# A change to a kernel

A Trainium2 kernel in raw Bass. Each change is traced through the code before it is run; then its result is given, and at the end why.

## The inputs

From the reference program:

~~~python
kernel_name = 'mk_gnn_ffn_d1_gnn_r8_753b46'
~~~

The reference program's inputs, by name, type and shape:

~~~text
x: float32 [6250, 256]
src: int32 [200000]
dst: int32 [200000]
L0_gnn_W_l: float32 [256, 256]
L0_gnn_b_l: float32 [256]
L0_gnn_W_r: float32 [256, 256]
L0_gnn_ln_gamma: float32 [256]
L0_gnn_ln_beta: float32 [256]
L0_ffn_gate_w: float32 [256, 8]
L0_ffn_gate_b: float32 [8]
L0_ffn_w1: float32 [8, 256, 1024]
L0_ffn_b1: float32 [8, 1024]
L0_ffn_w2: float32 [8, 1024, 256]
L0_ffn_b2: float32 [8, 256]
~~~

## The kernel

This version passes the check below. Parts that the changes do not touch are left out, as marked.

~~~python
from contextlib import ExitStack
import concourse.bass as bass
from concourse import mybir
F32 = mybir.dt.float32
I32 = mybir.dt.int32
F16 = mybir.dt.float16
ALU = mybir.AluOpType
ACT = mybir.ActivationFunctionType
AX = mybir.AxisListType
P = 128
N, D = 6250, 256
E = 200000
X, F = 8, 1024
CAP = -(-5 * N // (4 * X))
EPS = 1e-5
NT = -(-N // P)
# ... lines 17 to 19 left out
ROW = D + 4
PROB, TOKEN, RSTD, NMR = D, D + 1, D + 2, D + 3
NOBODY = 1 << 20
G = 8
PAIRS = (NT - 1) // (2 * G)
assert NT == PAIRS * 2 * G + 1
T = 14
assert T % 2 == 0
COLS = 6
BLOCK = P * COLS
SLOTS = 4
RUNS = -(-E // (BLOCK * SLOTS))
HALVES_T = 2 * T
PAD_RUNS = RUNS + HALVES_T
PADDED = PAD_RUNS * SLOTS * BLOCK
# ... lines 35 to 38 left out
CT = -(-E // (P * P))
NC = CT * P
GD = 8
NG = T * P // GD
TG = P // GD
# ... lines 44 to 49 stand in the diff
SCALE = 4096.0
GROW = 2 * D + 2
TOK_TILES = -(-CAP // P)
TOK_LAST = CAP - (TOK_TILES - 1) * P
# ... lines 54 to 58 left out
class Own:
    def __init__(self, eng, sem):
        self.eng, self.sem, self.n, self.off, self.per = eng, sem, 0, None, None
    def __call__(self, ins):
        ins.then_inc(self.sem, 1)
        self.n += 1
        return ins
    def wait(self):
        self.eng.wait_ge(self.sem, self.n if self.off is None else self.off + self.n)
    def wait_apart(self, passed):
        self.wait()
        self.eng.sem_inc(passed, 1)
# ... lines 71 to 75 left out
def groups(eng, body, own=None, per=0):
# ... lines 77 to 84 left out
class Ranges:
    def __init__(self, eng, name, count, highest):
        self.eng, self.highest = eng, highest
        self.regs = [eng.alloc_register(f"{name}{k}") for k in range(2 * count)]
    def load(self, row, first):
        self.eng.load(self.regs, row[0:1, bass.ds(first * 2, len(self.regs))])
    def __getitem__(self, k):
# ... lines 92 to 97 stand in the diff
def gnn_moe(nc, x, src, dst, w_l, b_l, w_r, gamma, beta, gate_w, gate_b, w1, b1, w2, b2, out):
    ctx = ExitStack()
    with ctx:
        def sb(name, shape, dt=F32):
            return ctx.enter_context(nc.sbuf_tensor(name, shape, dt))
        def ps(name, shape):
            return ctx.enter_context(nc.psum_tensor(name, shape, F32))
        def sem(name):
            return ctx.enter_context(nc.semaphore(name))
        xn_table = nc.dram_tensor("xn_table", (N, 2 * D), F16).ap()
        slot_table = nc.dram_tensor("slot_table", (X * CAP, ROW), F32).ap()
        src_table = nc.dram_tensor("src_table", (PADDED,), I32).ap()
# ... lines 110 to 120 stand in the diff
        sums_flat = sb("sums", [P, (NT + 1) * CNT])
        sums_from_one = sums_flat[:, :].rearrange("p (t d) -> p t d", t=NT + 1)
        sums = sums_from_one[:, 1:NT + 1, :]
        gath_flat = sb("gath", [P, SLOTS * COLS * GROW // 2])
        gath = gath_flat[:, :].bitcast(F16).rearrange("p (s k d) -> p s k d", s=SLOTS, k=COLS)
        chunk_ranges = gath_flat[:, 0:2 * NC].rearrange("p (q w t) -> p w t q", w=2, q=P)
        reached = gath_flat[:, 2 * NC:3 * NC]
        res_stage = gath_flat[:, 0:2 * G * D].rearrange("p (b g d) -> p b g d", b=2, g=G)
        stage_flat = sb("stage", [P, 2 * G * ROW])
# ... lines 130 to 138 stand in the diff
        ones16 = sb("ones16", [P, 2], F16)
        zeros16 = sb("zeros16", [P, P], F16)
        group_base = sb("group_base", [P, NG])
        group_edges = sb("group_edges", [P, 2, ROUNDS])
        group_span = sb("group_span", [P, 2, ROUNDS])
# ... lines 144 to 149 stand in the diff
        lane = sb("lane", [P, P])
        tile_base = sb("tile_base", [P, NT])
        w_l_gamma = sb("w_l_gamma", [P, DK * D + D])
        w_l_sb = w_l_gamma[:, 0:DK * D].rearrange("p (k d) -> p k d", k=DK)
# ... lines 154 to 161 left out
        src_ix = sb("src_ix", [P, SLOTS, COLS], I32)
        dst_ix = sb("dst_ix", [P, SLOTS, COLS], I32)
# ... lines 164 to 188 left out
        picked, score, descend, before, place = (route(k) for k in range(5))
# ... lines 190 to 213 left out
        pG = ps("pG", [P, 512])
        pD = pR[0]
        pH = [ps(f"pH{b}", [P, 512]) for b in range(2)]
        x_in, consts_in, b1_in, table_filled = (sem(s) for s in (
            "x_in", "consts_in", "b1_in", "table_filled"))
        pe_passed, dve_passed = sem("pe_passed"), sem("dve_passed")
        pool_consts = sem("pool_consts")
        pool_step = sem("pool_step")
        dve_step = sem("dve_step")
        high_ready, pieces_ready = sem("high_ready"), sem("pieces_ready")
        xn_ready, xn_stored, stage_free, xs_ready, transposed0, xT_sb0, r_ps0, r_sb0, r_biased, b1T_ps, b1T_sb = (
            sem(s) for s in ("xn_ready", "xn_stored", "stage_free", "xs_ready", "transposed0", "xT_sb0", "r_ps0",
                             "r_sb0", "r_biased", "b1T_ps", "b1T_sb"))
        pads_set, padded, chunks_in, spans_found, spans_stored, spans_in, pairs_found, pairs_stored, pairs_in = (
            sem(s) for s in ("pads_set", "padded", "chunks_in", "spans_found", "spans_stored", "spans_in", "pairs_found",
# ... lines 229 to 238 stand in the diff
        gathered = [sem(f"gathered{s}") for s in range(SLOTS)]
        slot_claimed, block_done, onehot_ready, rel_ready, sum_ps, sum_added = (sem(s) for s in (
            "slot_claimed", "block_done", "onehot_ready", "rel_ready", "sum_ps", "sum_added"))
        sums_ready, mean_ready, xT_ps2, xT_sb2, f_ps, f_sb, g_sb, x1_ready, x1_stored, x2_ready, gT_ps, gT_sb, gate_ps, gate_sb = (
            sem(s) for s in ("sums_ready", "mean_ready", "xT_ps2", "xT_sb2", "f_ps", "f_sb", "g_sb", "x1_ready", "x1_stored",
                             "x2_ready", "gT_ps", "gT_sb", "gate_ps", "gate_sb"))
        shifted, exped, picked_ready, counts_ps, slots_ready, dispatched = (sem(s) for s in (
            "shifted", "exped", "picked_ready", "counts_ps", "slots_ready", "dispatched"))
        weights_in = [sem(f"weights_in{b}") for b in range(2)]
        rows_in = [sem(f"rows_in{b}") for b in range(2)]
        in_normed, inT_ps, inT_sb, hid_ps, hid_sb, y_ps, y_taken, y_ready = (sem(s) for s in (
            "in_normed", "inT_ps", "inT_sb", "hid_ps", "hid_sb", "y_ps", "y_taken", "y_ready"))
        b1_set = sem("b1_set")
        scattered = [sem(f"scattered{b}") for b in range(2)]
        scatter_claimed, final_free, tail_cleared = (sem(s) for s in ("scatter_claimed", "final_free", "tail_cleared"))
# ... lines 254 to 256 left out
        def _(sp):
# ... lines 258 to 262 left out
            for w, at in enumerate((src_table, dst_table)):
                sp.dma_start(at[E:PADDED].rearrange("(p n) -> p n", p=PAD_P), pad_ix[:, w, :]).then_inc(padded, 16)
            sp.wait_ge(padded, 64)
            for at, of in ((dst_chunks, dst_table), (src_chunks, src_table)):
                sp.dma_start(at.bitcast(I32).rearrange("p (t e) -> p t e", t=CT),
                             of[0:NC * P].rearrange("(t p e) -> p t e", t=CT, p=P)).then_inc(chunks_in, 16)
# ... lines 269 to 277 left out
            sp.dma_start(gath_flat[:, 0:2 * NC], chunk_table.rearrange("(a c) -> a c", a=1).to_broadcast([P, 2 * NC])
                         ).then_inc(spans_in, 16)
            sp.wait_ge(pairs_found, 1)
            sp.dma_start(pair_table.rearrange("(r p c) -> p r c", r=ROUNDS, p=GP), pair_span[0:GP, :, :]
# ... lines 282 to 287 stand in the diff
                    sp.dma_start(xn_table[bass.ds(t0 * P, G * P), :].rearrange("(t p) d -> p t d", p=P),
                                 pieces[:, bass.ds(t0, G), :]).then_inc(xn_stored, 16)
                else:
                    sp.dma_start(xn_table[t0 * P:N, :], pieces[0:LAST, t0, :]).then_inc(xn_stored, 16)
                sp.wait_ge(transposed0, t0 + nt)
                sp.sem_inc(stage_free, 1)
                sp.wait_ge(r_biased, t0 + nt)
                sp.dma_start(rows_table[:, bass.ds(t0, nt), :], rows[:, bass.ds(t0, nt), 0:D]).then_inc(rows_spilled, 16)
                sp.wait_ge(res_biased, t0 + nt)
                sp.dma_start(res_table[:, bass.ds(t0, nt), :], res_stage[:, b, 0:nt, :]).then_inc(res_spilled, 16)
# ... lines 298 to 303 stand in the diff
            with sp.Fori(0, all_runs) as k:
                for s in range(SLOTS):
                    sp.wait_ge(block_done, k * SLOTS + s + 1)
                    for at, of in ((src_ix, src_table), (dst_ix, dst_table)):
# ... lines 308 to 313 stand in the diff
                    sp.dma_start(out[bass.ds(t0 * P, G * P), :].rearrange("(t p) d -> p t d", p=P),
                                 rows[:, bass.ds(t0, G), 0:D]).then_inc(x1_stored, 16)
                else:
                    sp.dma_start(out[t0 * P:N, :], rows[0:LAST, t0, 0:D]).then_inc(x1_stored, 16)
# ... lines 318 to 323 left out
            def load_rows(e, b):
                first = e * CAP
# ... lines 326 to 329 left out
                sp.dma_start(slot_rows[b][0:TOK_LAST, TOK_TILES - 1, :],
                             slot_table[bass.ds(first + full, TOK_LAST), :]).then_inc(rows_in[b], 16)
# ... lines 332 to 346 left out
        def _(pool):
# ... lines 348 to 374 left out
            nc.gpsimd.memset(fill[:, TOKEN:TOKEN + 1].bitcast(I32), NOBODY).then_inc(fill_ready, 1)
            def biases(t0, nt, b, g):
                pool.wait_ge(xs_ready, g + 1)
                v = rows[:, bass.ds(t0, nt), 0:D]
                nc.gpsimd.tensor_tensor(v, v, beta_sb[:, :].unsqueeze(1).to_broadcast([P, nt, D]),
                                        ALU.add).then_inc(r_biased, nt)
                pool.wait_ge(r_sb0, t0 + nt + 2)
                v = res_stage[:, b, 0:nt, :]
                nc.gpsimd.tensor_tensor(v, v, b_l_sb[:, :].unsqueeze(1).to_broadcast([P, nt, D]),
                                        ALU.add).then_inc(res_biased, nt)
# ... lines 385 to 387 left out
            for s in range(SLOTS):
                nc.gpsimd.memset(gath[:, s, :, 2 * D:2 * D + 1], 1.0).then_inc(fill_ready, 1)
            pool.wait_ge(xn_stored, 16 * (2 * PAIRS + 1))
            pool.wait_ge(ranges_ready, 1)
            all_runs = pool.value_load(meta[0:1, 2:3], min_val=1, max_val=PAD_RUNS)
            with pool.Fori(0, all_runs) as k:
                for s in range(SLOTS):
                    pool.wait_ge(index_in[s], k * 32 + 32)
                    pool.sem_inc(slot_claimed, 1)
                    for c in range(COLS):
# ... lines 398 to 403 stand in the diff
                n = P if t < NT - 1 else LAST
                nc.gpsimd.indirect_dma_start(
                    slot_table, bass.IndirectOffsetOnAxis(ap=slot_ix[0:n, t:t + 1], axis=0), rows[0:n, t, :], None,
                    bounds_check=X * CAP - 1, oob_is_err=False).then_inc(dispatched, 16)
            pool.wait_ge(x1_stored, 16 * (2 * PAIRS + 1))
            with pool.Fori(0, X // 2) as i:
                for b in range(2):
                    for m in range(TOK_TILES):
# ... lines 412 to 415 left out
                        pool.sem_inc(scatter_claimed, 1)
# ... lines 417 to 420 left out
                        pool.sem_inc(final_free, 1)
        @block.tensor
        def _(pe):
            def transpose_rows(at, of, n, ready, at_rows=P):
                for k in range(DK):
                    last = nc.tensor.transpose(at[:, k * P:k * P + n], of[0:n, k * P:(k + 1) * P], ident[0:n, 0:n])
                return last.then_inc(ready, 1)
            def linear(at, of, w, ready):
                for k in range(DK):
                    last = nc.tensor.matmul(at[:, 0:D], of[:, k * P:(k + 1) * P], w[:, k, :],
                                            start=(k == 0), stop=(k == DK - 1))
                return last.then_inc(ready, 1)
            pe.wait_ge(pool_consts, 10)
            pe.wait_ge(b1_in, 16)
            nc.tensor.transpose(pG[:, 0:X * FK], b1_rows[:, :], ident[0:X * FK, 0:X * FK]).then_inc(b1T_ps, 1)
# ... lines 436 to 451 left out
            for q in range(COL_COPIES):
                if q >= 2:
                    pe.wait_ge(cols_sb, q - 1)
                elif q == 0:
                    pe.wait_ge(xT_sb0, NT + 2)
                for k in range(4 * q, min(4 * q + 4, 2 * CT)):
# ... lines 458 to 465 stand in the diff
            pe.wait_ge(empty_counts, 1)
            first_run = pe.value_load(meta[0:1, 0:1], min_val=0, max_val=RUNS - 1)
            more_runs = pe.value_load(meta[0:1, 1:2], min_val=1, max_val=RUNS)
            group_pairs = Ranges(pe, "pe_pairs", TG // 2, NC // 2)
            block_tiles = Ranges(pe, "pe_tiles", SLOTS, NT)
            def count_group(g, q):
                c = q % 2
# ... lines 473 to 499 stand in the diff
                        nc.tensor.matmul(pS[:, 0:CNT], onehot[:, c, :], gath[:, s, c, D:D + CNT],
                                         start=(c == 0), stop=False)
                        last = nc.tensor.matmul(pS[:, 0:D], onehot[:, c, :], gath[:, s, c, 0:D],
                                                start=False, stop=(c == COLS - 1))
                    last.then_inc(sum_ps, 1)
                nc.tensor.matmul(pT[0][:, 0:1], zeros16[:, :], ones16[:, 0:1], start=True, stop=True
                                 ).then_inc(block_done, 1)
            nc.tensor.matmul(pS[:, 0:CNT], zeros16[:, :], lane16[:, 0:CNT], start=True, stop=True).then_inc(sum_ps, 1)
            with pe.Fori(0, T // 2) as i:
                for tb in range(2):
                    for u in range(TG // 2):
                        g = i * (2 * TG) + tb * TG + 2 * u
                        k = i * 4 + tb * 2 + u // SLOTS
                        if u % SLOTS == 0:
                            group_pairs.load(pair_row, g)
                            block_tiles.load(range_row, run_of(nc, first_run, k) * SLOTS)
                        count_group(g, 2 * u)
                        count_group(g + 1, 2 * u + 1)
                        if u == 0:
# ... lines 519 to 525 stand in the diff
            sum_sources(1, range(NT))
# ... lines 527 to 533 stand in the diff
                    if j < nt:
                        pe.wait_ge(xT_sb2, t0 + j + 1)
                        if j < 2:
                            pe.wait_ge(gT_sb, t0 + 2)
                        pe.wait_ge(mean_ready, t0 + j + 1)
                        transpose_rows(pT[j % 2], stage[:, b, j, 0:D], P, xT_ps2)
                    if j > 0:
                        pe.wait_ge(xT_sb2, t0 + j + 2)
                        pe.wait_ge(f_sb, t0 + j)
                        linear(pR[(j - 1) % 2], xT[:, (j - 1) % 2, :], w_l_sb, f_ps)
                for j in range(nt + 1):
# ... lines 545 to 548 left out
                    if j > 0:
# ... lines 550 to 552 left out
                        for k in range(DK):
                            last = nc.tensor.matmul(pG[:, (j - 1) * X:j * X], xT[:, (j - 1) % 2, k * P:(k + 1) * P],
                                                    gate_w_sb[:, k, :], start=(k == 0), stop=(k == DK - 1))
                        last.then_inc(gate_ps, 1)
# ... lines 557 to 560 left out
            nc.tensor.matmul(pR[1][:, 0:n8], ones[:, :], flat, start=True, stop=True).then_inc(counts_ps, 1)
            with pe.Fori(0, X // 2) as i:
                for b in range(2):
# ... lines 564 to 571 left out
                    for h, (c0, cn) in enumerate(HALVES):
                        for f in range(FK):
                            u = h * FK + f
                            pe.wait_ge(hid_sb, i * (4 * FK) + b * 2 * FK + u + 1)
                            for k in range(DK):
                                last = nc.tensor.matmul(pH[u % 2][:, 0:cn], w1_sb[b][:, k, f * P:(f + 1) * P],
                                                        inT[:, k, c0:c0 + cn], start=(k == 0), stop=(k == DK - 1))
                            last.then_inc(hid_ps, 1)
                    for m in range(TOK_TILES):
# ... lines 581 to 585 left out
                        pe.wait_ge(y_taken, tok0 + m + 1)
                        for f in range(FK):
                            last = nc.tensor.matmul(pR[m % 2][0:n, 0:D], hidden[:, f, m * P:m * P + n],
                                                    w2_sb[b][:, f, :], start=(f == 0), stop=(f == FK - 1))
                        last.then_inc(y_ps, 1)
        @block.scalar
        def _(act):
# ... lines 593 to 600 left out
            act.dma_start(slot_table[0:full * P, :].rearrange("(p t) d -> p t d", p=P),
                          fill[:, :].unsqueeze(1).to_broadcast([P, full, ROW])).then_inc(table_filled, 16)
            act.dma_start(slot_table[full * P:X * CAP, :], fill[0:X * CAP - full * P, :]).then_inc(table_filled, 16)
            for free, n in ((res_free, 2), (tile_summed, 1), (sums_taken, 1), (xT_sb0, 2), (r_sb0, 2), (xT_sb2, 2), (gT_sb, 2), (gate_sb, 1), (inT_sb, 2), (hid_sb, 2)):
                act.sem_inc(free, n)
            act.wait_ge(b1T_ps, 1)
            nc.scalar.copy(b1_sb[:, :], pG[:, 0:X * FK]).then_inc(b1T_sb, 1)
            def group0(t0, nt, b, g):
                act.wait_ge(xn_ready, t0 + nt)
                act.sem_inc(act_passed, 1)
                nc.scalar.activation(pieces[:, bass.ds(t0, nt), 0:D], stage[:, b, 0:nt, 0:D], ACT.Copy,
                                     scale=SCALE).then_inc(high_ready, 1)
                for j in range(nt + 1):
                    if j < nt:
                        act.wait_ge(transposed0, t0 + j + 1)
                        act.wait_ge(r_ps0, t0 + j + 1)
                        nc.scalar.copy(xT[:, j % 2, :], pT[j % 2][:, 0:D]).then_inc(xT_sb0, 1)
# ... lines 618 to 623 left out
            act.sem_inc(r_ps0, 2)
            groups(act, group0)
            act.wait_ge(stage_free, 2 + 2 * PAIRS + 1)
            for q in range(COL_COPIES):
                act.wait_ge(cols_ps, q + 1)
                n = min(4, 2 * CT - 4 * q) * P
                nc.scalar.copy(edge_cols[:, 4 * q * P:4 * q * P + n], pT[q % 2][:, 0:n]).then_inc(cols_sb, 1)
            act.wait_ge(rows_spilled, 16 * (2 * PAIRS + 1))
            with act.Fori(0, T // 2) as i:
                for tb in range(2):
# ... lines 634 to 642 stand in the diff
                    act.sem_inc(act_passed, 1)
                    at = sums_from_one[:, bass.ds(i * 2 + tb, 1), :].rearrange("p a d -> p (a d)")
                    nc.scalar.activation(at[:, D:CNT], pG[:, 0:1], ACT.Copy, scale=COUNT_SCALE)
                    nc.scalar.activation(at[:, 0:D], pD[:, 0:D], ACT.Copy, scale=COUNT_SCALE).then_inc(sums_taken, 1)
            act.wait_ge(tile_summed, T + 2)
            nc.scalar.activation(sums_from_one[:, T, D:CNT], pG[:, 0:1], ACT.Copy, scale=COUNT_SCALE)
            nc.scalar.activation(sums_from_one[:, T, 0:D], pD[:, 0:D], ACT.Copy,
                                 scale=COUNT_SCALE).then_inc(sums_taken, 1)
# ... lines 651 to 655 left out
            act.sem_inc(f_ps, 2)
            act.sem_inc(gate_ps, 2)
            act.wait_ge(sums_ready, 1)
            def group2(t0, nt, b, g):
                def mean(j):
                    nc.scalar.activation(stage[:, b, j, 0:D],
                                         sums[:, bass.ds(t0 + j, 1), 0:D].rearrange("p a d -> p (a d)"), ACT.Copy,
                                         scale=rdeg[:, bass.ds(t0 + j, 1)]).then_inc(mean_ready, 1)
                mean(0)
                for j in range(nt + 2):
                    if j + 1 < nt:
                        mean(j + 1)
                    if j < nt:
# ... lines 669 to 672 left out
                        nc.scalar.copy(xT[:, j % 2, :], pT[j % 2][:, 0:D]).then_inc(xT_sb2, 1)
                    if j > 1:
                        act.wait_ge(f_sb, t0 + j + 1)
                        v = resid[:, bass.ds(t0 + j - 2, 1), :].rearrange("p a d -> p (a d)")
                        nc.scalar.activation(v, v, ACT.Gelu).then_inc(g_sb, 1)
                for j in range(nt):
                    act.wait_ge(gT_ps, t0 + j + 1)
                    act.wait_ge(gate_ps, t0 + j + 1)
                    nc.scalar.copy(xT[:, j % 2, :], pT[j % 2][:, 0:D]).then_inc(gT_sb, 1)
                act.wait_ge(gate_ps, t0 + nt + 2)
                nc.scalar.copy(logits[:, bass.ds(t0, nt), :],
                               pG[:, 0:nt * X].rearrange("p (t e) -> p t e", e=X)).then_inc(gate_sb, 1)
# ... lines 685 to 689 left out
            act.sem_inc(hid_ps, 2)
            with act.Fori(0, X // 2) as i:
                for b in range(2):
# ... lines 693 to 701 left out
                    nc.scalar.copy(b1_now[:, b, :], b1_sb[:, bass.ds(i * (2 * FK) + b * FK, FK)]).then_inc(b1_set, 1)
                    act.wait_ge(b1_set, i * 2 + b + 1)
                    for h, (c0, cn) in enumerate(HALVES):
                        for f in range(FK):
                            u = h * FK + f
                            act.wait_ge(hid_ps, i * (4 * FK) + b * 2 * FK + u + 3)
                            if u == 0:
                                act.wait_ge(y_ps, tok0 + 1)
                            nc.scalar.activation(hidden[:, f, c0:c0 + cn], pH[u % 2][:, 0:cn], ACT.Relu,
                                                 bias=b1_now[:, b, f:f + 1]).then_inc(hid_sb, 1)
# ... lines 712 to 718 stand in the diff
                v, y, w = var[:, 0:nt], rs[:, 0:nt], nt_[:, 0:nt]
                own(nc.vector.tensor_scalar(v, mv[:, 0:nt, 1], EPS, None, ALU.add))
                own.wait()
                own(nc.vector.tensor_scalar(w.bitcast(I32), v.bitcast(I32), 1, None, ALU.logical_shift_right))
# ... lines 723 to 735 left out
            def moments(views):
                dve.sem_inc(dve_passed, 1)
                for j, v in enumerate(views):
                    own(nc.vector.bn_stats(bn[:, j, :], v))
                own.wait_apart(dve_passed)
# ... lines 741 to 755 left out
            nc.vector.engine_nop().then_inc(spans_found, 1)
# ... lines 757 to 802 left out
            blocks = SLOTS * RUNS
            spans = range_row[:, :].rearrange("p (b c) -> p b c", c=2)
# ... lines 805 to 809 left out
            for w, op in enumerate((ALU.min, ALU.max)):
                own(nc.vector.tensor_copy(in_cols(reached[0:1, :]), chunk_ranges[0:1, w, :, :]))
                own.wait()
                own(nc.vector.tensor_reduce(at_block, reached[0:1, 0:blocks * COLS].rearrange(
                    "p (b c) -> p b c", c=COLS), AX.X, op))
                own.wait()
                own(nc.vector.tensor_copy(spans[:, 0:blocks, w], at_block))
                own.wait()
            own(nc.vector.tensor_scalar(spans[:, 0:blocks, :], spans[:, 0:blocks, :], 7, None, ALU.logical_shift_right))
# ... lines 819 to 824 stand in the diff
            own(nc.vector.tensor_reduce(top, reached[0:1, 0:blocks * COLS].rearrange(
                "p (r c) -> p r c", r=RUNS), AX.X, ALU.max))
            own(nc.vector.tensor_scalar(back_up, count_up[0:1, 0:RUNS], -float(NC - RUNS), None, ALU.add))
            own.wait()
            own(nc.vector.scalar_tensor_tensor(seen, top, float(T * P), back_up, ALU.is_ge, ALU.mult))
# ... lines 830 to 844 left out
            nc.vector.engine_nop().then_inc(ranges_ready, 1)
            dve.wait_ge(x_in, 16 * 7)
            def group0(t0, nt, b, g):
                moments([tile_rows(t0 + j) for j in range(nt)])
                rsqrt(nt)
                dve.wait_ge(stage_free, g + 1)
                for j in range(nt):
                    nc.vector.tensor_scalar(stage[:, b, j, 0:D], tile_rows(t0 + j), rs[:, j:j + 1], nmr[:, j:j + 1],
                                            ALU.mult, ALU.add).then_inc(xn_ready, 1)
                dve.wait_ge(xn_ready, t0 + nt)
                v = rows[:, bass.ds(t0, nt), 0:D]
                nc.vector.tensor_tensor(v, v, stage[:, b, 0:nt, 0:D], ALU.add).then_inc(xs_ready, 1)
                dve.wait_ge(high_ready, g + 1)
                dve.sem_inc(dve_passed, 1)
                nc.vector.scalar_tensor_tensor(pieces[:, bass.ds(t0, nt), D:2 * D], stage[:, b, 0:nt, 0:D], SCALE,
                                               pieces[:, bass.ds(t0, nt), 0:D], ALU.mult, ALU.subtract
                                               ).then_inc(pieces_ready, nt)
            groups(dve, group0, own, 2 * (2 * G + RSQRT_STEPS))
            dve.wait_ge(cols_sb, COL_COPIES)
# ... lines 864 to 871 stand in the diff
            dve.wait_ge(pairs_in, 16)
            dve.wait_ge(fill_ready, 1 + SLOTS)
            first_run = dve.value_load(meta[0:1, 0:1], min_val=0, max_val=RUNS - 1)
            more_runs = dve.value_load(meta[0:1, 1:2], min_val=1, max_val=RUNS)
            group_pairs = Ranges(dve, "dve_pairs", TG // 2, NC // 2)
# ... lines 877 to 902 stand in the diff
                    dve.wait_ge(sum_ps, n)
                    v = sums[:, bass.ds(dve.snap(summed, min_val=0, max_val=NT - 1), 1), :].rearrange("p a d -> p (a d)")
                    nc.vector.tensor_tensor(v, v, pS[:, 0:CNT], ALU.add).then_inc(sum_added, 1)
                    nc.vector.tensor_scalar(dst_rel[:, :], dst_ix[:, s, :], tile_base[:, bass.ds(t, 1)], None,
                                            ALU.subtract).then_inc(rel_ready, 1)
                    dve.wait_ge(rel_ready, n)
                    nc.vector.tensor_tensor(onehot[:, :, :], lane[:, :].unsqueeze(1).to_broadcast([P, COLS, P]),
                                            dst_rel[:, :].unsqueeze(2).to_broadcast([P, COLS, P]),
# ... lines 911 to 917 stand in the diff
                    for u in range(TG // 2):
                        g = i * (2 * TG) + tb * TG + 2 * u
                        k = i * 4 + tb * 2 + u // SLOTS
                        if u % SLOTS == 0:
                            group_pairs.load(pair_row, g)
# ... lines 923 to 941 stand in the diff
            own.wait()
            own(nc.vector.reciprocal(rdeg[:, :], rdeg[:, :]))
            own.wait()
            nc.vector.tensor_scalar(rdeg[:, :], rdeg[:, :], 1.0 / SCALE, None, ALU.mult).then_inc(sums_ready, 1)
            dve.wait_ge(sums_ready, 1)
            def group2(t0, nt, b, g):
                for j in range(nt):
                    dve.wait_ge(f_ps, t0 + j + 3)
                    nc.vector.tensor_tensor(tile_res(t0 + j), pR[j % 2][:, 0:D], tile_res(t0 + j),
                                            ALU.add).then_inc(f_sb, 1)
# ... lines 952 to 966 left out
                for j in range(nt):
                    nc.vector.tensor_scalar(stage[:, b, j, 0:D], tile_rows(t0 + j), rs[:, j:j + 1], nmr[:, j:j + 1],
                                            ALU.mult, ALU.add).then_inc(x2_ready, 1)
                nc.vector.engine_nop().then_inc(x1_ready, 1)
# ... lines 971 to 974 left out
            largest, best, total, where, over, keep = (small[:, k, :] for k in range(6))
# ... lines 976 to 982 left out
            nc.vector.tensor_tensor(before, logits[:, :, :], wide(largest), ALU.subtract).then_inc(shifted, 1)
# ... lines 984 to 989 left out
            nc.vector.tensor_tensor(picked, descend, wide(best), ALU.is_equal).then_inc(picked_ready, 1)
# ... lines 991 to 1028 left out
            nc.vector.engine_nop().then_inc(slots_ready, 1)
            HUGE = 3.4028234e38
            def norm_rows(i, b):
                tok0 = i * (2 * TOK_TILES) + b * TOK_TILES
                dve.wait_ge(rows_in[b], i * 32 + 32)
                for m in range(TOK_TILES):
# ... lines 1035 to 1037 left out
                    nc.vector.tensor_scalar(normed[m % 2][0:n, :], r[0:n, m, 0:D], r[0:n, m, RSTD:RSTD + 1],
                                            r[0:n, m, NMR:NMR + 1], ALU.mult, ALU.add).then_inc(in_normed, 1)
# ... lines 1040 to 1083 left out
~~~

## The check

Each version is built for the chip and then run in the instruction-level simulator with its race detector on. The run must end, and the outputs must be finite and agree with the reference within bounds. A version can fail by a data race, a semaphore race, a deadlock, NaN or inf, wrong values, a read of memory that it has not written, or a refusal by the build. The simulator fills memory that was never written with NaN and refuses most reads of bytes that still belong to an earlier tile. The race detector takes semaphore waits and drains, with what follows from them, as order. Queue order serves between TensorE's matmuls and transposes, except in the row-tile case below; on another engine it does not order a compute instruction's write after an earlier compute instruction's read, whatever the distance. It also counts as data races, when nothing orders them, two engines on one PSUM bank and 32-partition quadrant, reads included; two matmuls from different row tiles of one tiling mode into one bank and quadrant; and two Pool instructions in which different Q7 cores both read or both write the same 16 partitions, the cores being counted from each operand's start partition. A wait on an engine's compute instruction covers its earlier compute instructions. Most reads of SBUF or PSUM bytes last written under another tensor's name are refused, padding included.

## Change 1, to the kernel above

~~~diff
--- before.py
+++ after.py
@@ -44,6 +44,9 @@
 GW = GD * NT
 ROUNDS = -(-NG // P)
 GP = NG // ROUNDS
+RING = 8
+assert NT * P + RING * (P + GW) <= NT * ROW
+MOST = 2048.0
 assert NG == ROUNDS * GP and NC * P <= PADDED and GW <= 512
 COUNT_SCALE = 16.0
 CNT = D + 1
@@ -92,6 +95,9 @@
         lo, hi = self.regs[2 * k:2 * k + 2]
         return (self.eng.snap(lo, min_val=0, max_val=self.highest - 1),
                 self.eng.snap(hi, min_val=1, max_val=self.highest))
+def block_of(nc, first_block, j):
+    return nc.s_assert_within(first_block + j, 0, PAD_RUNS * SLOTS - 1, skip_runtime_bounds_check_because=(
+        "either the last of all blocks alone or the blocks from 0 to SLOTS * RUNS - 1"))
 def run_of(nc, first_run, k):
     return nc.s_assert_within(first_run + k, 0, PAD_RUNS - 1, skip_runtime_bounds_check_because=(
         "the runs are first_run + at most max(RUNS - first_run, HALVES_T + 1) - 1, with first_run < RUNS"))
@@ -110,11 +116,14 @@
         dst_table = nc.dram_tensor("dst_table", (PADDED,), I32).ap()
         chunk_table = nc.dram_tensor("chunk_table", (2 * NC,), F32).ap()
         pair_table = nc.dram_tensor("pair_table", (NG * 2,), I32).ap()
+        range_table = nc.dram_tensor("range_table", (2 * SLOTS * PAD_RUNS,), I32).ap()
         rows_table = nc.dram_tensor("rows_table", (P, NT, D), F32).ap()
         res_table = nc.dram_tensor("res_table", (P, NT, D), F32).ap()
         rows_flat = sb("rows", [P, NT * ROW])
         rows = rows_flat[:, :].rearrange("p (t d) -> p t d", t=NT)
-        counts = rows_flat[:, 0:2 * NT * P].bitcast(F16).rearrange("p (b c h d) -> p b c h d", b=2, c=2, h=NT)
+        counts = rows_flat[:, 0:NT * P].bitcast(F16).rearrange("p (b h d) -> p b h d", b=2, h=NT)
+        ring = rows_flat[:, NT * P:NT * P + RING * (P + GW)].bitcast(F16).rearrange(
+            "p (r h w) -> p r h w", r=RING, h=2)
         res = sb("res", [P, NT * D])
         resid = res[:, :].rearrange("p (t d) -> p t d", t=NT)
         pieces = res[:, :].bitcast(F16).rearrange("p (t d) -> p t d", t=NT)
@@ -130,9 +139,9 @@
         stage = stage_flat[:, :].rearrange("p (b g d) -> p b g d", b=2, g=G)
         edge_cols = stage_flat[:, 0:2 * NC]
         lane_col, key_col = edge_cols[:, 0:NC], edge_cols[:, NC:2 * NC]
-        hot = stage_flat[:, 2 * NC:2 * NC + P + GW].bitcast(F16)
-        src_hot = [hot[:, h * P:(h + 1) * P] for h in range(2)]
-        key_hot = [hot[:, 2 * P + h * GW:2 * P + (h + 1) * GW] for h in range(2)]
+        def hots(pair, h):
+            v = ring[:, bass.ds(pair & (RING - 1), 1), h, :].rearrange("p a w -> p (a w)")
+            return v[:, 0:P], v[:, P:P + GW]
         pad_ix = stage_flat[0:PAD_P, 0:2 * PAD_N].bitcast(I32).rearrange("p (w n) -> p w n", w=2)
         onehot = sb("onehot", [P, COLS, P], F16)
         lane16 = sb("lane16", [P, GW], F16)
@@ -144,6 +153,10 @@
         pair_span = sb("pair_span", [P, ROUNDS, 2], I32)
         chunk_span = sb("chunk_span", [P, 2, CT])
         meta = sb("meta", [1, 4], I32)
+        again = sb("again", [1, 2], I32)
+        lane_edges = sb("lane_edges", [P, NG])
+        lanes_now = sb("lanes_now", [P, 2, TG])
+        over_sb = sb("over", [P, 6])
         ident = sb("ident", [P, P])
         upper = sb("upper", [P, P])
         ones = sb("ones", [P, P])
@@ -229,10 +242,14 @@
                              "pairs_stored", "pairs_in"))
         fill_ready, rows_spilled, res_spilled, res_biased, ranges_ready, tail_xs = (sem(s) for s in (
             "fill_ready", "rows_spilled", "res_spilled", "res_biased", "ranges_ready", "tail_xs"))
-        cols_ps, cols_sb, hots_ready, chunk_used, counts_ps1, high_counts, counts_taken, tile_summed, sums_taken = (
-            sem(s) for s in ("cols_ps", "cols_sb", "hots_ready", "chunk_used", "counts_ps1", "high_counts",
+        cols_ps, cols_sb, hots_ready, pair_used, counts_ps1, counts_taken, tile_summed, sums_taken = (
+            sem(s) for s in ("cols_ps", "cols_sb", "hots_ready", "pair_used", "counts_ps1",
                              "counts_taken", "tile_summed", "sums_taken"))
+        lanes_kept = sem("lanes_kept")
+        sp_passed, ranges_found = sem("sp_passed"), sem("ranges_found")
         res_free, all_added, w_l_in = sem("res_free"), sem("all_added"), sem("w_l_in")
+        ranges_saved, ranges_back, over_found, over_ps, again_ready = (sem(s) for s in (
+            "ranges_saved", "ranges_back", "over_found", "over_ps", "again_ready"))
         empty_counts, back, sums_cleared, act_passed = (sem(s) for s in (
             "empty_counts", "back", "sums_cleared", "act_passed"))
         index_in = [sem(f"index_in{s}") for s in range(SLOTS)]
@@ -282,6 +299,8 @@
                          ).then_inc(pairs_stored, 16)
             sp.wait_ge(pairs_stored, 16)
             sp.dma_start(pair_row[:, :], pair_table.rearrange("(a c) -> a c", a=1)).then_inc(pairs_in, 16)
+            sp.wait_ge(ranges_found, 1)
+            sp.dma_start(range_table.rearrange("(a c) -> a c", a=1), range_row).then_inc(ranges_saved, 16)
             def store_xn(t0, nt, b, g):
                 sp.wait_ge(pieces_ready, t0 + nt)
                 if nt == G:
@@ -298,6 +317,7 @@
                 sp.wait_ge(res_spilled, g * 16 + 16)
                 sp.sem_inc(res_free, 1)
             groups(sp, store_xn)
+            sp.wait_ge(ranges_saved, 16)
             sp.wait_ge(ranges_ready, 1)
             first_run = sp.value_load(meta[0:1, 0:1], min_val=0, max_val=RUNS - 1)
             all_runs = sp.value_load(meta[0:1, 2:3], min_val=1, max_val=PAD_RUNS)
@@ -308,6 +328,17 @@
                         sp.dma_start(at[:, s, :],
                                      of[bass.ds(run_of(nc, first_run, k) * (SLOTS * BLOCK) + s * BLOCK, BLOCK)
                                         ].rearrange("(p k) -> p k", k=COLS)).then_inc(index_in[s], 16)
+            sp.wait_ge(block_done, all_runs * SLOTS + SLOTS)
+            sp.sem_inc(sp_passed, 1)
+            sp.dma_start(range_row, range_table.rearrange("(a c) -> a c", a=1)).then_inc(ranges_back, 16)
+            sp.wait_ge(again_ready, 1)
+            first_block = sp.value_load(again[0:1, 0:1], min_val=0, max_val=PAD_RUNS * SLOTS - 1)
+            blocks_again = sp.value_load(again[0:1, 1:2], min_val=1, max_val=SLOTS * RUNS)
+            with sp.Fori(0, blocks_again) as j:
+                sp.wait_ge(block_done, all_runs * SLOTS + SLOTS + j)
+                for at, of in ((src_ix, src_table), (dst_ix, dst_table)):
+                    sp.dma_start(at[:, 0, :], of[bass.ds(block_of(nc, first_block, j) * BLOCK, BLOCK)
+                                                 ].rearrange("(p k) -> p k", k=COLS)).then_inc(index_in[0], 16)
             def store_x1(t0, nt, b, g):
                 sp.wait_ge(x1_ready, g + 1)
                 if nt == G:
@@ -398,6 +429,15 @@
                         nc.gpsimd.indirect_dma_start(
                             gath[:, s, c, 0:2 * D], None, xn_table,
                             bass.IndirectOffsetOnAxis(ap=src_ix[:, s, c:c + 1], axis=0)).then_inc(gathered[s], 16)
+            pool.wait_ge(again_ready, 1)
+            blocks_again = pool.value_load(again[0:1, 1:2], min_val=1, max_val=SLOTS * RUNS)
+            with pool.Fori(0, blocks_again) as j:
+                pool.wait_ge(index_in[0], all_runs * 32 + j * 32 + 32)
+                pool.sem_inc(slot_claimed, 1)
+                for c in range(COLS):
+                    nc.gpsimd.indirect_dma_start(
+                        gath[:, 0, c, 0:2 * D], None, xn_table,
+                        bass.IndirectOffsetOnAxis(ap=src_ix[:, 0, c:c + 1], axis=0)).then_inc(gathered[0], 16)
             pool.wait_ge(slots_ready, 2)
             pool.wait_ge(table_filled, 32)
             for t in range(NT):
@@ -458,8 +498,8 @@
                     last = nc.tensor.transpose(pT[q % 2][:, (k % 4) * P:(k % 4 + 1) * P],
                                                lane_key_f[:, k * P:(k + 1) * P], ident[:, :])
                 last.then_inc(cols_ps, 1)
-            chunk, item = pe.alloc_register("pe_chunk"), pe.alloc_register("pe_item")
-            pe.reg_mov(chunk, 0)
+            pair, item = pe.alloc_register("pe_pair"), pe.alloc_register("pe_item")
+            pe.reg_mov(pair, 0)
             pe.reg_mov(item, 0)
             pe.wait_ge(pairs_in, 16)
             pe.wait_ge(r_sb0, NT + 2)
@@ -473,27 +513,29 @@
                 pe.wait_ge(counts_taken, g + 1)
                 nc.tensor.matmul(pH[c][:, 0:GW], zeros16[:, :], lane16[:, :], start=True, stop=False)
                 with pe.Fori(*group_pairs[q % (TG // 2)]):
+                    pe.reg_add(pair, pair, 1)
+                    n = pe.snap(pair, min_val=1)
+                    pe.wait_ge(hots_ready, n)
+                    pe.sem_inc(pe_passed, 1)
                     for h in range(2):
-                        pe.reg_add(chunk, chunk, 1)
-                        pe.wait_ge(hots_ready, pe.snap(chunk))
-                        nc.tensor.matmul(pH[c][:, 0:GW], src_hot[h], key_hot[h], start=False, stop=False
-                                         ).then_inc(chunk_used, 1)
+                        src_hot, key_hot = hots(n, h)
+                        last = nc.tensor.matmul(pH[c][:, 0:GW], src_hot, key_hot, start=False, stop=False)
+                    last.then_inc(pair_used, 1)
                 nc.tensor.matmul(pH[c][:, 0:GW], zeros16[:, :], lane16[:, :], start=False, stop=True
                                  ).then_inc(counts_ps1, 1)
             def sum_sources(b, sources):
                 for h in sources:
-                    for part in range(2):
-                        first, last = h == 0 and part == 0, h == NT - 1 and part == 1
-                        of = counts[:, b, part, h, :]
-                        nc.tensor.matmul(pG[:, 0:1], of, ones16[:, 0:1], start=first, stop=last)
-                        nc.tensor.matmul(pD[:, 0:D], of, pieces[:, h, D:2 * D], start=first, stop=False)
-                        done = nc.tensor.matmul(pD[:, 0:D], of, pieces[:, h, 0:D], start=False, stop=last)
+                    first, last = h == 0, h == NT - 1
+                    of = counts[:, b, h, :]
+                    nc.tensor.matmul(pG[:, 0:1], of, ones16[:, 0:1], start=first, stop=last)
+                    nc.tensor.matmul(pD[:, 0:D], of, pieces[:, h, D:2 * D], start=first, stop=False)
+                    done = nc.tensor.matmul(pD[:, 0:D], of, pieces[:, h, 0:D], start=False, stop=last)
                 if h == NT - 1:
                     done.then_inc(tile_summed, 1)
-            def sum_block(s, k):
+            def sum_block(s, k, tiles):
                 pe.wait_ge(gathered[s], k * (16 * COLS) + 16 * COLS)
                 pe.sem_inc(pe_passed, 1)
-                with pe.Fori(*block_tiles[s]):
+                with pe.Fori(*tiles):
                     pe.reg_add(item, item, 1)
                     pe.wait_ge(onehot_ready, pe.snap(item))
                     for c in range(COLS):
@@ -519,7 +561,7 @@
                             pe.wait_ge(counts_taken, i * (2 * TG) + tb * TG + 2)
                             pe.wait_ge(sums_taken, i * 2 + tb + 1)
                         sum_sources(1 - tb, SOURCES[2 * u])
-                        sum_block(u % SLOTS, k)
+                        sum_block(u % SLOTS, k, block_tiles[u % SLOTS])
                         sum_sources(1 - tb, SOURCES[2 * u + 1])
             pe.wait_ge(counts_taken, NG + 2)
             pe.wait_ge(sums_taken, T + 1)
@@ -527,7 +569,17 @@
             with pe.Fori(0, more_runs) as k:
                 block_tiles.load(range_row, run_of(nc, first_run, k + HALVES_T) * SLOTS)
                 for s in range(SLOTS):
-                    sum_block(s, k + HALVES_T)
+                    sum_block(s, k + HALVES_T, block_tiles[s])
+            pe.wait_ge(over_found, 1)
+            nc.tensor.matmul(pG[:, 0:1], ones[:, :], over_sb[:, 0:1], start=True, stop=True).then_inc(over_ps, 1)
+            pe.wait_ge(again_ready, 1)
+            all_runs = pe.value_load(meta[0:1, 2:3], min_val=1, max_val=PAD_RUNS)
+            first_block = pe.value_load(again[0:1, 0:1], min_val=0, max_val=PAD_RUNS * SLOTS - 1)
+            blocks_again = pe.value_load(again[0:1, 1:2], min_val=1, max_val=SLOTS * RUNS)
+            one_block = Ranges(pe, "pe_again", 1, NT)
+            with pe.Fori(0, blocks_again) as j:
+                one_block.load(range_row, block_of(nc, first_block, j))
+                sum_block(0, all_runs + j, one_block[0])
             pe.wait_ge(w_l_in, 32)
             def group2(t0, nt, b, g):
                 for j in range(nt + 1):
@@ -634,9 +686,14 @@
                     act.wait_ge(tile_summed, i * 2 + tb + 1)
                     for q in range(TG):
                         act.wait_ge(counts_ps1, i * (2 * TG) + tb * TG + q + 1)
-                        nc.scalar.activation(counts[:, tb, 0, :, q * GD:(q + 1) * GD].rearrange("p h d -> p d h"),
+                        nc.scalar.activation(counts[:, tb, :, q * GD:(q + 1) * GD].rearrange("p h d -> p d h"),
                                              pH[q % 2][:, 0:GW].rearrange("p (d h) -> p d h", d=GD), ACT.Copy,
-                                             scale=1.0 / COUNT_SCALE).then_inc(high_counts, 1)
+                                             scale=1.0 / COUNT_SCALE, accum_out=lanes_now[:, tb, q:q + 1]
+                                             ).then_inc(counts_taken, 1)
+                    act.wait_ge(counts_taken, i * (2 * TG) + tb * TG + TG + 2)
+                    act.sem_inc(act_passed, 1)
+                    nc.scalar.copy(lane_edges[:, bass.ds(i * (2 * TG) + tb * TG, TG)], lanes_now[:, tb, :]
+                                   ).then_inc(lanes_kept, 1)
                     act.wait_ge(tile_summed, i * 2 + tb + 2)
                     if tb == 0:
                         act.wait_ge(sums_cleared, 1)
@@ -712,7 +769,7 @@
         @block.vector
         def _(dve):
             own = Own(dve, dve_step)
-            for free, n in ((stage_free, 2), (block_done, SLOTS), (sum_added, 1), (chunk_used, 2), (counts_taken, 2), (f_sb, 2), (y_taken, 2), (y_ps, 1),
+            for free, n in ((stage_free, 2), (block_done, SLOTS), (sum_added, 1), (pair_used, RING), (counts_taken, 2), (f_sb, 2), (y_taken, 2), (y_ps, 1),
                             (final_free, 2)):
                 dve.sem_inc(free, n)
             def rsqrt(nt):
@@ -819,6 +876,8 @@
             own.wait()
             own(nc.vector.tensor_scalar(spans[:, 0:blocks, 1], spans[:, 0:blocks, 1], 1.0, None, ALU.add))
             own.wait()
+            nc.vector.engine_nop().then_inc(ranges_found, 1)
+            dve.wait_ge(ranges_saved, 16)
             for w in range(2):
                 own(nc.vector.tensor_scalar(spans[:, 0:blocks, w], spans[:, 0:blocks, w], float(T + w),
                                             float(NT - 1 + w), ALU.max, ALU.min))
@@ -864,8 +923,8 @@
             dve.wait_ge(res_biased, NT)
             nc.vector.memset(sums_flat[:, :], 0.0).then_inc(sums_cleared, 1)
             dve.wait_ge(sums_cleared, 1)
-            chunk, item = dve.alloc_register("dve_chunk"), dve.alloc_register("dve_item")
-            dve.reg_mov(chunk, 0)
+            counted, item = dve.alloc_register("dve_pair"), dve.alloc_register("dve_item")
+            dve.reg_mov(counted, 0)
             dve.reg_mov(item, 0)
             summed = dve.alloc_register("dve_summed")
             dve.reg_mov(summed, T)
@@ -877,26 +936,21 @@
             block_tiles = Ranges(dve, "dve_tiles", SLOTS, NT)
             def one_hots(g, q):
                 with dve.Fori(*group_pairs[q % (TG // 2)]) as pair:
+                    dve.reg_add(counted, counted, 1)
+                    n = dve.snap(counted, min_val=1)
+                    dve.wait_ge(pair_used, n)
+                    dve.sem_inc(dve_passed, 1)
                     for h in range(2):
-                        dve.reg_add(chunk, chunk, 1)
-                        dve.wait_ge(chunk_used, dve.snap(chunk))
-                        dve.sem_inc(dve_passed, 1)
-                        nc.vector.tensor_scalar(src_hot[h], lane16[:, 0:P], lane_col[:, bass.ds(pair * 2 + h, 1)], None,
+                        src_hot, key_hot = hots(n, h)
+                        nc.vector.tensor_scalar(src_hot, lane16[:, 0:P], lane_col[:, bass.ds(pair * 2 + h, 1)], None,
                                                 ALU.is_equal)
-                        nc.vector.tensor_scalar(key_hot[h], lane16[:, :], key_col[:, bass.ds(pair * 2 + h, 1)],
-                                                group_base[:, bass.ds(g, 1)], ALU.subtract, ALU.is_equal
-                                                ).then_inc(hots_ready, 1)
-            def low_counts(g, tb, q):
-                dve.wait_ge(high_counts, g + 1)
-                nc.vector.scalar_tensor_tensor(
-                    counts[:, tb, 1, :, q * GD:(q + 1) * GD].rearrange("p h d -> p d h"),
-                    pH[q % 2][:, 0:GW].rearrange("p (d h) -> p d h", d=GD), 1.0 / COUNT_SCALE,
-                    counts[:, tb, 0, :, q * GD:(q + 1) * GD].rearrange("p h d -> p d h"),
-                    ALU.mult, ALU.subtract).then_inc(counts_taken, 1)
-            def sum_block(s, k):
+                        last = nc.vector.tensor_scalar(key_hot, lane16[:, :], key_col[:, bass.ds(pair * 2 + h, 1)],
+                                                       group_base[:, bass.ds(g, 1)], ALU.subtract, ALU.is_equal)
+                    last.then_inc(hots_ready, 1)
+            def sum_block(s, k, tiles):
                 dve.wait_ge(index_in[s], k * 32 + 32)
                 dve.sem_inc(dve_passed, 1)
-                with dve.Fori(*block_tiles[s]) as t:
+                with dve.Fori(*tiles) as t:
                     dve.reg_add(item, item, 1)
                     n = dve.snap(item)
                     dve.wait_ge(sum_added, n)
@@ -911,7 +965,7 @@
                                             ALU.is_equal).then_inc(onehot_ready, 1)
                     dve.reg_mov(summed, t)
             dve.wait_ge(rows_spilled, 16 * (2 * PAIRS + 1))
-            nc.vector.memset(rows_flat[:, NT * P:2 * NT * P], 0.0).then_inc(empty_counts, 1)
+            nc.vector.memset(rows_flat[:, NT * P // 2:NT * P], 0.0).then_inc(empty_counts, 1)
             dve.wait_ge(empty_counts, 1)
             with dve.Fori(0, T // 2) as i:
                 for tb in range(2):
@@ -923,19 +977,51 @@
                             block_tiles.load(range_row, run_of(nc, first_run, k) * SLOTS)
                         one_hots(g, 2 * u)
                         one_hots(g + 1, 2 * u + 1)
-                        low_counts(g, tb, 2 * u)
-                        sum_block(u % SLOTS, k)
-                        low_counts(g + 1, tb, 2 * u + 1)
+                        sum_block(u % SLOTS, k, block_tiles[u % SLOTS])
             with dve.Fori(0, more_runs) as k:
                 block_tiles.load(range_row, run_of(nc, first_run, k + HALVES_T) * SLOTS)
                 for s in range(SLOTS):
-                    sum_block(s, k + HALVES_T)
+                    sum_block(s, k + HALVES_T, block_tiles[s])
+            dve.wait_ge(sums_taken, T + 2)
+            dve.wait_ge(lanes_kept, T)
+            own(nc.vector.tensor_reduce(over_sb[:, 1:2], lane_edges[:, :], AX.X, ALU.max))
+            own.wait()
+            nc.vector.tensor_scalar(over_sb[:, 0:1], over_sb[:, 1:2], MOST / COUNT_SCALE, None, ALU.is_gt
+                                    ).then_inc(over_found, 1)
+            dve.wait_ge(over_ps, 1)
+            own(nc.vector.tensor_scalar(over_sb[:, 1:2], pG[:, 0:1], 1.0, None, ALU.min))
+            own.wait()
+            own(nc.vector.tensor_scalar(over_sb[:, 2:3], over_sb[:, 1:2], -1.0, 1.0, ALU.mult, ALU.add))
+            own.wait()
+            own(nc.vector.tensor_scalar(over_sb[0:1, 3:4], over_sb[0:1, 1:2], float(SLOTS * RUNS - 1), 1.0,
+                                        ALU.mult, ALU.add))
+            own(nc.vector.tensor_scalar(over_sb[0:1, 4:5], over_sb[0:1, 2:3], float(PAD_RUNS * SLOTS - 1), None, ALU.mult))
+            own.wait()
+            own(nc.vector.tensor_copy(again[:, 0:1], over_sb[0:1, 4:5]))
+            own(nc.vector.tensor_copy(again[:, 1:2], over_sb[0:1, 3:4]))
+            dve.wait_ge(ranges_back, 16)
+            for w in range(2):
+                own(nc.vector.tensor_scalar(spans[:, :, w], spans[:, :, w], float(T - 1 + w), None, ALU.min))
+            own.wait()
+            nc.vector.engine_nop().then_inc(again_ready, 1)
+            v = sums_flat[:, CNT:(T + 1) * CNT]
+            dve.wait_ge(sum_added, dve.snap(item) + 1)
+            dve.sem_inc(dve_passed, 1)
+            own(nc.vector.tensor_scalar(v, v, over_sb[:, 2:3], None, ALU.mult))
+            own.wait()
+            dve.wait_ge(again_ready, 1)
+            all_runs = dve.value_load(meta[0:1, 2:3], min_val=1, max_val=PAD_RUNS)
+            first_block = dve.value_load(again[0:1, 0:1], min_val=0, max_val=PAD_RUNS * SLOTS - 1)
+            blocks_again = dve.value_load(again[0:1, 1:2], min_val=1, max_val=SLOTS * RUNS)
+            one_block = Ranges(dve, "dve_again", 1, NT)
+            with dve.Fori(0, blocks_again) as j:
+                one_block.load(range_row, block_of(nc, first_block, j))
+                sum_block(0, all_runs + j, one_block[0])
             dve.wait_ge(sum_added, dve.snap(item) + 1)
             dve.wait_ge(sum_ps, dve.snap(item) + 1)
             v = sums[:, bass.ds(dve.snap(summed, min_val=0, max_val=NT - 1), 1), :].rearrange("p a d -> p (a d)")
             nc.vector.tensor_tensor(v, v, pS[:, 0:CNT], ALU.add).then_inc(all_added, 1)
             dve.wait_ge(all_added, 1)
-            dve.wait_ge(sums_taken, T + 2)
             dve.wait_ge(back, 32)
             dve.wait_ge(w_l_in, 32)
             own(nc.vector.tensor_scalar(rdeg[:, :], sums[:, :, D], 1.0, None, ALU.max))
~~~

### Trace

1. Hunks in order.
   - Constants: `RING = 8`, `MOST = 2048.0`, and an assert on ring space.
   - `block_of` is new, and so is DRAM `range_table`.
   - `counts` shrinks from two f16 parts to one; `ring` (8 pair slots, 2 halves) follows it in `rows_flat`; `hots(pair, h)` replaces the two fixed hots in `stage_flat`.
   - New SBUF: `again`, `lane_edges`, `lanes_now`, `over_sb`.
   - Semaphores: `pair_used` replaces `chunk_used`, `high_counts` goes, and `lanes_kept`, `sp_passed`, `ranges_found`, `ranges_saved`, `ranges_back`, `over_found`, `over_ps`, `again_ready` arrive.
   - SP saves and reloads the ranges and has a second index loop; Pool has a second gather loop.
   - PE loops per pair, sums one counts part, and has a redo loop. ACT writes counts with `accum_out`. DVE drops `low_counts` and adds an overflow test, a masking of `sums` and a redo loop.

2. Sizes. NT = 49, P = 128, GW = 8·49 = 392, ROW = 260. `counts` takes 6272 fp32 words, which is 2·49·128 f16. `ring` takes 8·(128+392) = 4160 words, which is 8·2·520 f16. The total 10432 is below 49·260 = 12740. Each half holds 128 + 392 = 520 f16, matching `v[:, 0:P], v[:, P:P + GW]`. New SBUF per partition: `lane_edges` NG = 14·128/8 = 224 words (896 B), `lanes_now` 2·16 words, and small ones, about 1.1 KB. The full SBUF total cannot be formed from the printed lines.

3. Ring protocol. DVE's counter goes 1, 2, 3 and so on, with `dve.wait_ge(pair_used, n)` and an initial 8. Pair 1 waits 1; pair 8 waits 8; pair 9 waits 9, meaning PE has finished pair 1, which used slot 1&7 = 1, as 9&7 does. PE waits `hots_ready` ≥ n, raised once per pair by the last of four DVE instructions; a wait on an instruction covers earlier ones. The last of two matmuls raises `pair_used`. The counter starts at zero on both engines and both use the same `pair_row`.
   Could different increments meet `pair_used` ≥ n? The only others are the initial `dve.sem_inc(free, n)` on the same engine, in the same form as the rest.

4. Do first writes to `ring` and `counts` follow the spill of `rows`? DVE has `dve.wait_ge(rows_spilled, 16 * (2 * PAIRS + 1))` before the memset and one_hots. ACT has the same wait. The one-hots no longer use the old `hot` bytes in `stage_flat`; `lane_col` and `key_col` remain.

5. `counts` buffer b = 1 is read by the first `sum_sources(1 - tb)` and is zeroed before it. Buffer 1 is f16 6272 to 12543, which is words 3136 to 6271; the memset covers `NT * P // 2:NT * P`, the same range. PE waits `empty_counts` ≥ 1.

6. Counts handoff. ACT waits `counts_ps1` ≥ g+1, reads pH[q%2], and raises `counts_taken` (initial 2). PE waits `counts_taken` ≥ g+1 before reusing the bank: g = 2 needs 3, which is g = 0 taken. The printed PE wait for tile tb is `i * (2 * TG) + tb * TG + 2`, all of the previous tile's counts, before `sum_sources(1 - tb)`. At the end, `NG + 2`. DVE's former read of pH is gone, so removing `high_counts` loses no ordering. ACT's overwrite of `counts[tb]` follows `tile_summed` ≥ i·2+tb+1; with the initial 1, tile 2 waits 3, so two sums are done, the second being of buffer 0 (the first summed the empty buffer 1). That matches.

7. The `accum_out` sums over 392 columns of scaled counts and lands in `lanes_now[:, tb, q:q+1]`. Is it complete when copied? `act.wait_ge(counts_taken, … + TG + 2)` stands before `lane_edges` is written. At tile 0 that is 18, initial 2 plus 16. On reuse two tiles later, the next write of `lanes_now[:, tb]` must follow that copy's read. The copy raises `lanes_kept`, and no printed ACT line waits on it. In between come `act.wait_ge(tile_summed, i * 2 + tb + 2)`, then the pD copy raising `sums_taken`, which PE waits before the next tile's sum: `sums_taken` ≥ i·2+tb+1. That PE wait covers ACT's earlier copy; PE's `tile_summed` then comes back to ACT by `act.wait_ge(tile_summed, …)`. So for tile 2: tile 0's copy precedes tile 0's `sums_taken`, the second increment counting an initial 1; PE waits 2 at tile 1, before its sum, and ACT at tile 2 waits `tile_summed` ≥ 3, raised after that sum. Closed.

8. Is the accumulation's value correct? The scale is 1/16, and COUNT_SCALE appears in the overflow test as `MOST / COUNT_SCALE` = 128. The out dtype is f16: counts/16 is exact up to 2048 edges, since 11-bit integers are exact. The lane total above 2048 triggers the redo. The fp32 accumulation of multiples of 1/16 is exact.

9. Range save. DVE raises `ranges_found` by `engine_nop` after `own.wait()`; SP waits it and stores `range_row`; DVE waits `ranges_saved` before the clamp. `range_table` has 2·SLOTS·PAD_RUNS words. `spans` is split over all of `range_row`; padded blocks are set in left-out lines either before or after. If the pad entries are first written after the save, the store reads bytes not yet written, a read that the simulator refuses. With the normal redo, `first_block` = PAD_RUNS·SLOTS-1, the last block alone: its range must have been written before the save. The lines 805 to 809 stand before the loop and may set it; they are left out. `range_row` is passed to the DMA as an AP, while `range_row[:, :]` is sliced elsewhere, so it is probably an AP view, as `pair_row[:, :]` is used either way.

10. Reload order. SP waits `block_done` ≥ all_runs·4+4 before overwriting `range_row`. `block_done` has initial SLOTS, and each block on PE raises it. So all PE blocks are done, PE's register loads of `range_row` included. Are DVE's loads of `range_row` done? PE's last block with a nonempty range needs `onehot_ready` from DVE, which follows DVE's load for that run. Ranges have at least one tile: the clamp gives min ≤ T..NT-1 and max ≥ T+1, so every block has an item. PE's matmul of the last run therefore follows DVE's load. Closed.

11. First redo block. SP: `block_done` ≥ all_runs·4+4+0, free already. It rewrites `src_ix[:,0]` and `dst_ix[:,0]`; DVE's reads of `dst_ix` precede its onehots, and Pool's gathers precede PE's. Pool waits `index_in[0]` ≥ all_runs·32+32, correct since slot 0 had all_runs loads. Pool's gather into `gath[:,0]` follows SP's `block_done` wait through `index_in`. PE waits `gathered[0]` ≥ (all_runs+j)·96+96. all_runs must equal HALVES_T + more_runs; the SP loop's `all_runs` and PE's `k + HALVES_T` agreed already.

12. Does waiting order cycle? SP waits `again_ready`, raised by DVE after `ranges_back` (SP, before that wait) and `over_ps` (PE, after `over_found`). DVE waits `sums_taken` ≥ T+2 and `lanes_kept` ≥ T from ACT, and ACT waits `tile_summed` T+2 from PE. No cycle. Pool reads `again` after `again_ready`. ACT's moved `sums_taken` wait still precedes the mask.

13. Is pG free for the `over_ps` matmul? ACT's last pG read is before `sums_taken` T+2, which DVE waits before raising `over_found`. DVE then reads pG after `over_ps`; a later PE write to pG is gating, behind PE's wait for `again_ready`, which DVE raises after that read.

14. Values. Normal: min(count,1) = 0, keep = 1, `blocks_again` = 1, first block the last one. Its src and dst are pads, or the spans clamp: `spans[..,0]` min T-1 = 13, `spans[..,1]` min T = 14. A pad block's range would be clamped into 13..14. Contribution to tile 13 would come from its dst; the pads held nobody before. `summed` becomes 13. The flush logic adds pS for tile `summed`, preceded by a first flush of the previous item. In the mask, `sums_flat[CNT:(T+1)*CNT]` is tiles 0..T-1 through `sums_from_one[:, 1:…]`. ACT writes these at indices 1..T for i·2+tb, one sum behind, consistent.

15. Does the mask race with the pending adds? `dve.wait_ge(sum_added, item + 1)` covers all adds, which touch tiles from T anyway. In the redo's first item the flush adds pS to the old `summed` tile after `sum_ps`, as usual.

16. `spans[:, :, w]` reload: writes two interleaved columns, both by `own`, then `own.wait()`. Loads on PE and DVE follow `again_ready`; DVE waits it itself. `again` is int32 written from fp32 by `tensor_copy`, with the same `own.wait()`. `own` counts outside the loops: `own.off` is handled in left-out code, and later `own` use existed after the loops.

17. Partition and legality: `over_sb[0:1, …]` and `again` start at partition 0. `accum_out` on ScalarE is an accumulator output the Trainium skill grants ACTIVATE. The fp32 matmul with `ones` [128,128] and `over_sb[:,0:1]` sums lanes to every partition, so `over_sb[:,2:3]` is a full per-partition scalar. `over_sb` column 1 is rewritten after column 0's read has reached `over_found` and PE's `over_ps`.

18. Weighing. No fault is found in the printed lines. The riskiest access is the reload of `range_row` over registers' loads, closed by `sp.wait_ge(block_done, all_runs * SLOTS + SLOTS)`; next is the ring reuse, closed by `dve.wait_ge(pair_used, n)`. The remaining doubt is the last pad block's range in left-out lines and the SBUF total. The forecast is a pass.

Verdict before the run: it passes the check (chance of passing: 69 in 100).

### Result

The version passed the check.

## Why change 1 passed

A near version failed with a data race:

~~~text
RaceCondition: Single-core race (core 0)
WRITE(over) without proper synchronization with prior op READ(over) which is DVE instruction #3381, but this WRITE is only synchronized with DVE instructions through #3380.
Prior Instruction I-10308 : DVE TensorScalarPtr wait:S[dve_step]>=261 out=[dt.float32@over_set+3:[[4, 1], [1, 1]]] in=[dt.float32@over_set+1:[[4, 1], [1, 1]], 263, 1] op0=AluOpType.mult reverse0=False op1=AluOpType.add reverse1=False apply_transpose=False is_tensor_scalar_addr=False is_scalar_tensor_tensor=False is_tensor_tensor_scan=False negate_second_output=False  update:S[dve_step]++1
[cut]
~~~

From that version to this one:

~~~diff
--- before.py
+++ after.py
@@ -157,5 +157,5 @@
         lane_edges = sb("lane_edges", [P, NG])
         lanes_now = sb("lanes_now", [P, 2, TG])
-        over_sb = sb("over", [P, 4])
+        over_sb = sb("over", [P, 6])
         ident = sb("ident", [P, P])
         upper = sb("upper", [P, P])
@@ -996,7 +996,7 @@
             own(nc.vector.tensor_scalar(over_sb[0:1, 3:4], over_sb[0:1, 1:2], float(SLOTS * RUNS - 1), 1.0,
                                         ALU.mult, ALU.add))
-            own(nc.vector.tensor_scalar(over_sb[0:1, 1:2], over_sb[0:1, 2:3], float(PAD_RUNS * SLOTS - 1), None, ALU.mult))
-            own.wait()
-            own(nc.vector.tensor_copy(again[:, 0:1], over_sb[0:1, 1:2]))
+            own(nc.vector.tensor_scalar(over_sb[0:1, 4:5], over_sb[0:1, 2:3], float(PAD_RUNS * SLOTS - 1), None, ALU.mult))
+            own.wait()
+            own(nc.vector.tensor_copy(again[:, 0:1], over_sb[0:1, 4:5]))
             own(nc.vector.tensor_copy(again[:, 1:2], over_sb[0:1, 3:4]))
             dve.wait_ge(ranges_back, 16)
~~~

The decisive place is a run of small DVE results kept in `over_sb`. The line for column 3 reads `over_sb[0:1, 1:2]`, and the next instruction, with no `own.wait()` between, produces the block index. In the passing version that instruction writes `over_sb[0:1, 4:5]` in a tensor six columns wide, and no earlier instruction reads column 4. One `own.wait()` then covers both results before the copies into `again`.

In the near version the index went to column 1 of a four-column tensor. The message gives the prior instruction as out `over_set+3`, in `over_set+1`, and says the write is synchronised only through #3380, one short of reader #3381. The writer's entry is cut; it is the `over_sb[0:1, 1:2]` line ending in `float(PAD_RUNS * SLOTS - 1)`, the only write to column 1 after that reader and one that the repair moves to column 4.

The rule comes from the check's description: off TensorE, queue order does not order a compute instruction's write after an earlier compute instruction's read, whatever the distance. The Trainium skill's PSUM page calls the VectorE queue strict FIFO, and its VectorE page measures read-after-write staleness; neither measures this write-after-read. The effect on a chip was not run.

The other rewrite of column 1, by `ALU.min`, is ordered after its reader: `over_found`, the PE matmul, then `dve.wait_ge(over_ps, 1)`.

The trace in hindsight. The forecast was right. Step 17 came nearest: it ordered the `ALU.min` rewrite of column 1, but it never compared the column 3 reader with the neighbouring column 4 write.

Step 10, "so every block has an item": the printed clamp covers `spans[:, 0:blocks, w]`, blocks 0 to 263; pads 264 to 375 rest on left-out lines. Step 14, "clamped into 13..14": `ALU.min` bounds only from above, so 13 and 14 are ceilings. Step 14, "at indices 1..T for i·2+tb": the loop writes 0 to 13, and index 14 follows it. Step 12, "ACT's moved `sums_taken` wait": the moved line is `dve.wait_ge(sums_taken, T + 2)`, a wait on the Vector engine.

Steps 9 and 14 also guessed at pad contents. The pass settles for the tested input that the reload and the redo its counts select work and that space suffices; the printed lines do not show which redo that was.

To carry over. When a change adds a chain of small DVE results sharing one scratch tensor, check each write against every earlier reader of that column that no wait or drain yet covers, not only each read against its producer.
